# A change to a kernel

A Trainium2 kernel in raw Bass. Each change is traced through the code before it is run; then its result is given, and at the end why.

## The inputs

The reference program's inputs, by name, type and shape:

~~~text
x: float32 [8, 256, 128]
ctx_1024: float32 [8, 512, 128]
mask_1x1xSxS2_ff0: float32 [1, 1, 256, 512]
L0_xattn_Wq: float32 [128, 128]
L0_xattn_Wk: float32 [128, 128]
L0_xattn_Wv: float32 [128, 128]
L0_xattn_Wo: float32 [128, 128]
L0_ffn_gate_w: float32 [16, 128]
L0_ffn_bias_e: float32 [16]
L0_ffn_up_w: float32 [16, 64, 128]
L0_ffn_down_w: float32 [16, 128, 64]
L0_ffn_shared_up: float32 [256, 128]
L0_ffn_shared_down: float32 [128, 256]
L1_xattn_W: float32 [128, 256]
L1_xattn_b: float32 [128]
L1_ffn_w_router: float32 [128, 8]
L1_ffn_w_up: float32 [7, 128, 512]
L1_ffn_w_gate: float32 [7, 128, 512]
L1_ffn_w_down: float32 [7, 512, 128]
L1_ffn_ws_up: float32 [128, 512]
L1_ffn_ws_gate: float32 [128, 512]
L1_ffn_ws_down: float32 [512, 128]
L2_xattn_Wq: float32 [128, 128]
L2_xattn_bq: float32 [128]
L2_xattn_Aq: float32 [16, 128]
L2_xattn_Bq: float32 [128, 16]
L2_xattn_Wf: float32 [256, 128]
L2_xattn_bf: float32 [256]
L2_xattn_Af: float32 [16, 128]
L2_xattn_Bf: float32 [256, 16]
L2_xattn_Wp: float32 [128, 128]
L2_xattn_bp: float32 [128]
L2_xattn_Ap: float32 [16, 128]
L2_xattn_Bp: float32 [128, 16]
L2_ffn_gate: float32 [128, 8]
L2_ffn_experts_w1: float32 [8, 128, 512]
L2_ffn_experts_w2: float32 [8, 512, 128]
L2_ffn_experts_w3: float32 [8, 128, 512]
L3_xattn_Wq: float32 [128, 128]
L3_xattn_bq: float32 [128]
L3_xattn_Wk: float32 [128, 128]
L3_xattn_bk: float32 [128]
L3_xattn_Wv: float32 [128, 128]
L3_xattn_bv: float32 [128]
L3_xattn_Wo: float32 [128, 128]
L3_xattn_bo: float32 [128]
L3_ffn_expert_sel: float32 [64, 128]
L3_ffn_keys: float32 [64, 128, 128]
L3_ffn_values: float32 [64, 128, 128]
~~~

## The kernel

This version passes the check below. Parts that the changes do not touch are left out, as marked.

~~~python
from contextlib import ExitStack
import numpy as np
import concourse.bass as bass
from concourse import mybir
F32 = mybir.dt.float32
BF16 = mybir.dt.bfloat16
F16 = mybir.dt.float16
I32 = mybir.dt.int32
U32 = mybir.dt.uint32
ACT = mybir.ActivationFunctionType
ALU = mybir.AluOpType
AX = mybir.AxisListType
ds = bass.ds
P = 128
B = 8
# ... lines 16 to 24 left out
PARTS = 3
# ... lines 26 to 30 left out
E_GATED = 8
# ... lines 32 to 35 left out
REGION = N
TABLE3 = E3 * REGION + E3 * P
ZEROS = 2048
ZERO_PIECES = 17
ROUTED_SCALE = 2.5
L0_AT = E_GATED * GATED_COLS
ZERO_AT = L0_AT + 2 * 10 * P + 16
IOTA_AT, TRI_AT, PART_AT, BEFORE_AT, FIELD_AT, CONSTS = 0, 64, 192, 193, 209, 213
class Count:
    def __init__(self, eng, sem, base=0):
        self.eng, self.sem, self.base, self.n = eng, sem, base, 0
# ... lines 47 to 49 left out
    def wait(self):
        self.eng.wait_ge(self.sem, self.base + self.n)
# ... lines 52 to 54 left out
class Core:
    def __init__(self, nc, ctx):
        self.nc, self.ctx = nc, ctx
        self.used = []
        self.norms = 0
        self.x = self.sb("x", [P, NT + TPB, P], F32)
        self.xn = self.sb("xn", [P, NT, P], F32)
        self.xnT = self.sb("xnT", [P, N], F32)
        self.wa = self.sb("wa", [P, 64 * 256], F32)
        self.wb = self.sb("wb", [P, 8 * 1536], F32)
        self.ident = self.sb("ident", [P, P], F32)
        self.ident_bf = self.sb("ident_bf", [P, P], BF16)
        self.ones = self.sb("ones", [P, P], F32)
        self.stats = self.sb("stats", [P, NT + TPB, 6], F32)
        self.mean_var = self.sb("mean_var", [P, NT, 2], F32)
        self.std = self.sb("std", [P, NT], F32)
        self.rstd = self.sb("rstd", [P, NT], F32)
        self.shift = self.sb("shift", [P, NT], F32)
        self.ctx_sum = self.sb("ctx_sum", [P, B], F32)
        self.const = self.sb("const", [P, CONSTS], F32)
        self.w0_in, self.w1_in, self.w2_in, self.w3_in = (self.sem(f"w{n}_in") for n in range(4))
        self.rows_zero = self.sem("rows_zero")
        self.norm = {n: self.sem("norm_" + n) for n in ("stats", "var", "std", "by_dve", "by_act", "turned", "kept")}
        self.scattered, self.back_in = self.sem("scattered"), [self.sem(f"back_in{k}") for k in range(8)]
# ... lines 79 to 84 stand in the diff
        at = slice(tile, tile + 1) if isinstance(tile, int) else ds(tile, 1)
        return self.nc.vector.bn_stats(self.stats[:, at, :].rearrange("p o s -> p (o s)"), self.x[:, at, :].rearrange("p o d -> p (o d)"))
    def sb(self, name, shape, dt):
        return self.ctx.enter_context(self.nc.sbuf_tensor(name, shape, dt))
    def sem(self, name):
        return self.ctx.enter_context(self.nc.semaphore(name))
class Phase:
    def __init__(self, c, tag):
        self.c, self.tag, self.buffers, self.signals, self.sems = c, tag, ExitStack(), ExitStack(), []
    def __enter__(self):
        return self
    def sb(self, name, shape, dt):
        return self.buffers.enter_context(self.c.nc.sbuf_tensor(self.tag + name, shape, dt))
    def sem(self, name):
        s = self.signals.enter_context(self.c.nc.semaphore(self.tag + name))
        self.sems.append(s)
        return s
    def __exit__(self, *error):
        self.c.used.append(self)
        return self.buffers.__exit__(*error)
def zero_used(c, sp):
    numbers = sorted(s.num for phase in c.used for s in phase.sems)
    while numbers:
        first = last = numbers.pop(0)
        while numbers and numbers[0] == last + 1:
            last = numbers.pop(0)
        sp.sem_clear(range(first, last + 1))
# ... lines 112 to 115 left out
def need(eng, sem, n):
    if not isinstance(n, int) or n > 0:
        eng.wait_ge(sem, n)
def norm_phase(c, n):
# ... lines 120 to 122 left out
    by = {0: ("by_dve", 3), 1: ("by_dve", 3), 2: ("by_dve", 3), 3: ("by_act", 1)}
    def tiles_of(name):
        return [t for t in range(NT) if by[t % 4][0] == name]
    with nc.Block() as block:
# ... lines 127 to 144 left out
        def _(act):
# ... lines 146 to 148 left out
            for t in tiles_of("by_act"):
                nc.scalar.activation(c.xn[:, t, :], c.x[:, TPB + t, :], ACT.Identity, bias=c.shift[:, t:t + 1],
                                     scale=c.rstd[:, t:t + 1]).then_inc(c.norm["by_act"], 1)
            for q in range(QUADS):
                act.wait_ge(turned, QUADS * n + q + 1)
                nc.scalar.copy(c.xnT[:, 512 * q:512 * q + 512], c.bank[q][:, :]).then_inc(kept, 1)
        @block.tensor
        def _(pe):
            for t in range(NT):
                name, share = by[t % 4]
                pe.wait_ge(c.norm[name], share * (QUADS * n + t // 4) + (t % 4 if share == 3 else 0) + 1)
                last = nc.tensor.transpose(c.bank[t // 4][:, P * (t % 4):P * (t % 4) + P], c.xn[:, t, :], c.ident[:, :])
                if t % 4 == 3:
                    last.then_inc(turned, 1)
    release_used(c)
def background(c, layer, arg, sp, i):
    if layer == 0:
        cols, rows = L0_AT // 8, TABLE // 8
        sp.dma_start(c.wa[:, ds(cols * i, cols)], arg["f1_w"][:, ds(cols * i, cols)]).then_inc(c.w1_in, 16)
        zeros = c.wa[:, ZERO_AT:ZERO_AT + 1024].unsqueeze(1).to_broadcast([P, rows // 1024, 1024])
        sp.dma_start(c.rows_in[ds(rows * i, rows), :].rearrange("(p n r) d -> p n (r d)", p=P, r=8), zeros).then_inc(c.rows_zero, 16)
    else:
        if i < 2:
            cols = E_GATED * GATED_COLS // 8
            sp.wait_ge(c.rows3_zero, 16 * ZERO_PIECES)
            sp.dma_start(c.wb[:, cols * (6 + i):cols * (7 + i)], arg["f2_w"][:, cols * (6 + i):cols * (7 + i)]).then_inc(c.w2_in, 16)
        cols = 2 * P * E3 // 8
        sp.dma_start(c.wa[:, ds(cols * i, cols)], arg["f3_w"][:, ds(cols * i, cols)]).then_inc(c.w3_in, 16)
def attention_phase(c, layer, arg):
    nc = c.nc
    causal = layer == 2
    keys = 2 * P if causal else CTX
    kt_n = keys // P
    NA = NB = 1 if causal else 2
    SPAN = 384 if causal else 1024
    scale = float(D) ** -0.5
    tag = f"a{layer}_"
    with Phase(c, tag) as ph:
        sb, sem = ph.sb, ph.sem
        w = sb("w", [P, 4, P], F32)
        ctxT = sb("ctxT", [P, 2, keys], F32)
        k_full = sb("k_full", [P, keys], F32)
        q_full = sb("q_full", [P, TOK], F32)
        k_part = sb("k_part", [P, PARTS, keys], BF16)
        q_part = sb("q_part", [P, PARTS, TOK], BF16)
        KS = sb("KS", [P, 2, J, keys], BF16)
# ... lines 195 to 204 left out
        k_dram = nc.dram_tensor(tag + "k_dram", [2, SLOTS, P, keys], BF16)
        q_dram = nc.dram_tensor(tag + "q_dram", [2, SLOTS, P, TOK], BF16)
# ... lines 207 to 210 left out
            E = sb("E", [P, EBUFS, SPAN], F32)
# ... lines 212 to 237 left out
        loaded, mask_in = sem("loaded"), sem("mask_in")
# ... lines 239 to 257 left out
        def reach(eng, s, n):
            if n > 0:
                eng.wait_ge(s, n)
# ... lines 261 to 265 left out
        def q_slots(b, first, n):
            return q_dram[b % 2, first:first + n].rearrange("s r k -> r s k"), q_part[:, 0:n, :]
# ... lines 268 to 275 left out
        with nc.Block() as block:
            @block.sync
            def _(sp):
                def load_ctx(b):
                    sp.dma_start(ctxT[:, b % 2, :], arg["ctxT"][:, b, 0:keys]).then_inc(ctx_in[b % 2], 16)
                def k_out(b):
                    reach(sp, parts_k, b + 1)
                    for first, n, part in ((0, 3, 0), (3, 2, 1), (5, 1, 2)):
                        sp.dma_start(k_dram[b % 2, first:first + n].rearrange("s r k -> r s k"),
                                     k_part[:, part:part + 1, :].to_broadcast([P, n, keys])).then_inc(out_k, 16)
                def q_out(b):
                    reach(sp, parts_q, b + 1)
                    for first, n in ((0, 3), (3, 2), (5, 1)):
                        sp.dma_start(*q_slots(b, first, n)).then_inc(out_q, 16)
                def parts_out(b, first=False):
                    for g in range(2):
                        reach(sp, stack[b % 2][g], 64 * (b // 2))
                    if first:
# ... lines 294 to 313 left out
                if causal:
                    load_ctx(0)
                    sp.dma_start(w[:, :, :], arg["a2_w"]).then_inc(loaded, 16)
                    sp.dma_start(lora_a[:, :, :], arg["a2_lora_a"]).then_inc(loaded, 16)
                    sp.dma_start(lora_b[:, :, :], arg["a2_lora_b"]).then_inc(loaded, 16)
                    sp.dma_start(bias_qk[:, :], arg["a2_bias_qk"]).then_inc(loaded, 16)
                    sp.dma_start(bias_row[:, :, :], arg["a2_bias_row"]).then_inc(loaded, 16)
                    sp.dma_start(bias_v[:, :], arg["a2_bias_v"]).then_inc(loaded, 16)
                    load_ctx(1)
                else:
                    xs = arg["x"].rearrange("b (t p) d -> p (b t) d", p=P)
                    sp.dma_start(c.x[:, TPB:TPB + 4, :], xs[:, 0:4, :]).then_inc(x_in[0], 16)
                    sp.dma_start(w[:, :, :], arg["a0_w"]).then_inc(loaded, 16)
# ... lines 327 to 338 left out
                parts_out(1, first=True)
# ... lines 340 to 346 left out
                for i in range(B):
# ... lines 348 to 360 left out
                    background(c, layer, arg, sp, i)
# ... lines 362 to 463 left out
            def _(dve):
# ... lines 465 to 472 left out
                def normalise_x(tiles, n):
                    first, last = tiles[0], tiles[-1] + 1
# ... lines 475 to 477 left out
                    rstd = c.rstd[:, first:last]
                    nc.vector.tensor_scalar(rstd, c.mean_var[:, first:last, 1], EPS, None, ALU.add).then_inc(var, 1)
                    dve.wait_ge(std, n + 1)
                    nc.vector.reciprocal(rstd, c.std[:, first:last]).then_inc(var, 1)
# ... lines 482 to 583 left out
            def _(act):
# ... lines 585 to 594 left out
                def keep_k(b):
# ... lines 596 to 598 left out
                    bias = bias_qk[:, 1:2] if causal else 0.0
                    nc.scalar.activation(k_part[:, 0, :], misc[:, 0:keys], ACT.Identity, bias=bias)
                    nc.scalar.activation(k_full[:, :], misc[:, 0:keys], ACT.Identity, bias=bias).then_inc(full_k, 1)
                def keep_q(b, bank=misc):
# ... lines 603 to 605 left out
                    bias = bias_q[:, :] if causal else 0.0
                    nc.scalar.activation(q_part[:, 0, :], bank[:, 0:TOK], ACT.Identity, bias=bias, scale=scale)
                    nc.scalar.activation(q_full[:, :], bank[:, 0:TOK], ACT.Identity, bias=bias, scale=scale).then_inc(full_q, 1)
# ... lines 609 to 633 left out
                if causal:
                    act.wait_ge(loaded, LOADS)
                    nc.scalar.mul(bias_q[:, :], bias_qk[:, 0:1], scale).then_inc(bias_scaled, 1)
                    nc.scalar.activation(bias_vv[:, :], c.ident[:, :], ACT.Identity, bias=bias_v[:, :], scale=0.0).then_inc(bias_scaled, 1)
# ... lines 638 to 644 left out
                for first, n in ((0, 3), (3, 2), (5, 1)):
                    nc.scalar.dma_start(*q_slots(0, first, n)).then_inc(out_q, 16)
# ... lines 647 to 685 left out
            def _(pe):
# ... lines 687 to 736 left out
                def weigh_v(b, g, k):
# ... lines 738 to 743 left out
                    for m in range(4):
                        h = 4 * g + m
                        first = P * k if causal else 0
                        at = 2 * P * k if causal else TOK * k
                        last = nc.tensor.matmul(o_bank[G % 2][32 * m:32 * m + PVC, first:TOK], V[:, b % 2, k, h, :],
                                                E[:, h % EBUFS, at:at + TOK - first], start=(k == 0), stop=(k == kt_n - 1))
# ... lines 750 to 860 left out
                pe.wait_ge(loaded, LOADS)
# ... lines 862 to 880 left out
                project_q(1, b_bank[1])
                if causal:
                    pe.wait_ge(bias_scaled, 2)
                else:
                    pe.wait_ge(moved, 2)
                pe.wait_ge(full_q, 1)
                pe.wait_ge(setup, SETUP)
                if causal:
                    program(False)
                else:
                    masked = pe.value_load(any_mask_i[0:1, 0:1], min_val=0, max_val=1)
                    with pe.If(masked > 0):
                        program(True)
                    with pe.Else():
                        program(False)
        release_used(c)
CHUNK = 512
NC = N // CHUNK
# ... lines 899 to 909 stand in the diff
    order = list(range(weighted, tiles)) + list(range(weighted))
    RB = 3 if gate else 12
    r = ph.sb("relu", [P, RB, CHUNK], F32)
    prod = ph.sb("prod", [P, 2, CHUNK], F32)
    hT = hidden[:, 0:2 * tiles * CHUNK].rearrange("p (b i t) -> p b i t", b=2, i=tiles)
    up_bank, side_bank, down_bank = c.bank[0:2], c.bank[2:4], c.bank[4:6]
    sides = tiles if gate else weighted
    up_done, side_done, act_done, prod_done, h_done = (ph.sem(n) for n in ("up_done", "side_done", "act_done", "prod_done", "h_done"))
    down_done, x_done = ph.sem("down_done"), ph.sem("x_done")
    if gate:
        h_done = prod_done
    DOWN_AT = 1 if gate else 4
    X_AT = 3 if gate else 7
    def side_number(q, k):
        if gate:
            return tiles * q + k
        return None if order[k] >= weighted else weighted * q + k - (tiles - weighted)
    with nc.Block() as block:
        @block.sync
        def _(sp):
            router.loads(sp)
        @block.tensor
        def _(pe):
            def up_product(q, k):
                n, i = tiles * q + k, order[k]
                need(pe, act_done if not gate else prod_done, n - 1)
                rhs = c.xnT[:, CHUNK * (first + q):CHUNK * (first + q + 1)]
                nc.tensor.matmul(up_bank[n % 2][:, :], up[i], rhs, start=True, stop=True).then_inc(up_done, 1)
            def side_product(q, k):
# ... lines 939 to 941 left out
                rhs = c.xnT[:, CHUNK * (first + q):CHUNK * (first + q + 1)]
# ... lines 943 to 945 left out
                else:
                    lhsT, rows = router.scale_rows(i, q)
# ... lines 948 to 956 left out
            router.pe(pe)
            for q in range(chunks):
                if q == 0 and not gate:
                    for k in range(tiles):
                        up_product(q, k)
                    router.pe_weights(pe)
                for k in range(tiles):
                    if q or gate:
                        up_product(q, k)
                    side_product(q, k)
                    if k == DOWN_AT and q:
                        down_product(q - 1)
            down_product(chunks - 1)
        @block.scalar
        def _(act):
            router.act(act)
            for q in range(chunks):
                for k in range(tiles):
                    n = tiles * q + k
                    if gate:
                        act.wait_ge(side_done, n + 1)
                        need(act, h_done, n + 1 - RB)
                        nc.scalar.activation(r[:, n % RB, :], side_bank[n % 2][:, :], ACT.Silu).then_inc(act_done, 1)
                    else:
# ... lines 981 to 987 stand in the diff
        def _(dve):
            def add_to_x(q):
                dve.wait_ge(down_done, q + 1)
                xs = c.x[:, TPB + TPC * (first + q):TPB + TPC * (first + q + 1), :]
                nc.vector.tensor_tensor(xs, xs, down_bank[q % 2][:, :].rearrange("p (t d) -> p t d", t=TPC), ALU.add).then_inc(x_done, 1)
                if not gate:
                    dve.wait_ge(x_done, q + 1)
                    for t in range(TPC):
                        c.take_stats(TPB + TPC * (first + q) + t)
            router.dve(dve)
            for q in range(chunks):
                for k in range(tiles):
                    n, m = tiles * q + k, side_number(q, k)
                    if k == X_AT and q:
                        add_to_x(q - 1)
                    if m is None:
                        continue
                    dve.wait_ge(act_done, n + 1)
# ... lines 1006 to 1015 left out
            router.dve_last(dve)
        @block.gpsimd
        def _(pool):
            router.pool(pool)
            if not gate:
                for q in range(chunks):
                    for k in range(tiles):
                        n, m = tiles * q + k, side_number(q, k)
                        need(pool, down_done, q - 1)
                        if m is None:
                            pool.wait_ge(act_done, n + 1)
                            first = r[:, n % RB, :]
                        else:
                            pool.wait_ge(prod_done, m + 1)
                            first = prod[:, m % 2, :]
                        nc.gpsimd.tensor_tensor(hT[:, q % 2, order[k], :], first, r[:, n % RB, :], ALU.mult).then_inc(h_done, 1)
class Router0:
    def __init__(self, c, ph, arg):
        self.c, self.arg = c, arg
        self.w = c.wa[:, L0_AT + 2 * HID0 * P:L0_AT + 2 * HID0 * P + E0]
        sb = ph.sb
        self.bias = sb("bias", [P, E0], F32)
        self.spread_f = sb("spread_f", [PARTS * E0, 8 * P], F32)
        self.spread = sb("spread", [PARTS * E0, 8 * P], BF16)
        self.scores = sb("scores", [P, NT, E0], F32)
        self.sc = sb("sc", [P, NT, E0], F32)
        self.pair = sb("pair", [P, 6, NT * 4], F32)
        self.group = sb("group", [P, NT, 4], F32)
        self.beats = sb("beats", [P, 2, NT, 4, 4], F32)
        self.rank = sb("rank", [P, NT, 4], F32)
        self.masked = sb("masked", [P, NT, E0], F32)
        self.top = sb("top", [P, NT, 8], F32)
        self.at = sb("at", [P, NT, 8], U32)
        self.at_f = sb("at_f", [P, NT, 4], F32)
        self.hot = sb("hot", [P, NT, 4, E0], F32)
        self.weight = sb("weight", [P, NT, E0], F32)
        self.den = sb("den", [P, NT], F32)
        self.part = sb("part", [P, NT, PARTS, E0], BF16)
        self.partT = sb("partT", [PARTS * E0, N], BF16)
        self.loaded, self.logits, self.scored = ph.sem("r_loaded"), ph.sem("r_logits"), ph.sem("r_scored")
        self.step, self.ready = ph.sem("r_step"), ph.sem("r_ready")
        self.turned, self.kept, self.copied = ph.sem("r_turned"), ph.sem("r_kept"), ph.sem("r_copied")
# ... lines 1058 to 1063 stand in the diff
        for t in range(NT):
            last = nc.tensor.matmul(c.bank[7][:, E0 * t:E0 * t + E0], c.xnT[:, P * t:P * t + P], self.w, start=True, stop=True)
        last.then_inc(self.logits, 1)
    def pe_weights(self, pe):
        nc, c = self.c.nc, self.c
        pe.wait_ge(self.ready, 1)
        for t in range(NT):
            out = c.bank[6 + t // 8][:, :].bitcast(BF16)[0:PARTS * E0, P * (t % 8):P * (t % 8) + P]
            last = nc.tensor.transpose(out, self.part[:, t, :, :].rearrange("p m e -> p (m e)"), c.ident_bf[:, :])
            if t % 8 == 7:
                last.then_inc(self.turned, 1)
        pe.wait_ge(self.kept, 2)
        pe.wait_ge(self.copied, 1)
    def scale_rows(self, i, q):
        return self.spread[:, P * i:P * i + P], self.partT[:, CHUNK * q:CHUNK * q + CHUNK]
    def act(self, act):
# ... lines 1080 to 1090 stand in the diff
            act.wait_ge(self.turned, half + 1)
            nc.scalar.copy(self.partT[:, 1024 * half:1024 * half + 1024],
                           c.bank[6 + half][:, :].bitcast(BF16)[0:PARTS * E0, :]).then_inc(self.kept, 1)
    def dve_last(self, dve): pass
    def pool(self, pool):
        self.c.nc.gpsimd.memset(self.c.wb[:, 8 * 1536 - ZEROS:], 0.0).then_inc(self.c.zeros_set, 1)
        pool.wait_ge(self.loaded, 32)
        self.c.nc.gpsimd.tensor_copy(self.spread[:, :], self.spread_f[:, :]).then_inc(self.copied, 1)
    def dve(self, dve):
        nc, c = self.c.nc, self.c
        v = nc.vector
        step = Count(dve, self.step)
        dve.wait_ge(self.loaded, 32)
        dve.wait_ge(self.scored, 1)
        step.link(v.tensor_tensor(self.sc[:, :, :], self.scores[:, :, :], self.bias[:, :].unsqueeze(1).to_broadcast([P, NT, E0]), ALU.add))
        a, b, cc, d = (self.sc[:, :, :].rearrange("p t (g m) -> p (t g) m", g=4)[:, :, m] for m in range(4))
        hi1, lo1, hi2, lo2, both, rest = (self.pair[:, m, :] for m in range(6))
        step.add(v.tensor_tensor(hi1, a, b, ALU.max))
        step.add(v.tensor_tensor(lo1, a, b, ALU.min))
# ... lines 1110 to 1120 left out
        before = c.const[:, BEFORE_AT:BEFORE_AT + 16].rearrange("p (g h) -> p g h", g=4).unsqueeze(1).to_broadcast([P, NT, 4, 4])
# ... lines 1122 to 1139 left out
        weight = self.weight[:, :, :]
        step.link(v.tensor_tensor(weight, weight, self.scores[:, :, :], ALU.mult))
        step.link(v.tensor_reduce(self.den[:, :], weight, AX.X, ALU.add))
        step.link(v.tensor_scalar(self.den[:, :], self.den[:, :], 1e-20, None, ALU.add))
        step.link(v.reciprocal(self.den[:, :], self.den[:, :]))
        step.link(v.scalar_tensor_tensor(out=weight, in0=weight, scalar=ROUTED_SCALE, in1=self.den[:, :].unsqueeze(2).to_broadcast([P, NT, E0]),
                                         op0=ALU.mult, op1=ALU.mult))
        part = [self.part[:, :, m, :] for m in range(PARTS)]
        step.link(v.tensor_copy(part[0], weight))
        step.link(v.tensor_tensor(weight, weight, part[0], ALU.subtract))
        step.link(v.tensor_copy(part[1], weight))
        v.tensor_tensor(part[2], weight, part[1], ALU.subtract).then_inc(self.ready, 1)
def layer0_ffn(c, arg):
    with Phase(c, "f0_") as ph:
        router = Router0(c, ph, arg)
        up = [c.wa[:, L0_AT + P * i:L0_AT + P * i + P] for i in range(HID0)]
        down = [c.wa[:, L0_AT + P * (HID0 + i):L0_AT + P * (HID0 + i) + P] for i in range(HID0)]
        dense_block(c, ph, up, None, down, 8, router, c.wb)
# ... lines 1158 to 1182 stand in the diff
                pe.wait_ge(rows_ready, 1)
                for t in range(NT):
                    out = c.bank[t // 4][:, P * (t % 4):P * (t % 4) + P]
                    nc.tensor.matmul(out, c.xnT[:, P * t:P * t + P], w[:, 0, :], start=True, stop=False)
                    nc.tensor.matmul(out, one_hot[:, t // TPB, :], rows[:, :], start=False, stop=True).then_inc(out_done, 1)
            @block.scalar
            def _(act):
# ... lines 1190 to 1196 stand in the diff
                    dve.wait_ge(out_done, 4 * (q + 1))
                    xs = c.x[:, TPB + 4 * q:TPB + 4 * q + 4, :]
                    nc.vector.tensor_tensor(xs, xs, c.bank[q][:, :].rearrange("p (t d) -> p t d", t=4), ALU.add).then_inc(added, 1)
                    dve.wait_ge(added, q + 1)
                    for t in range(4):
                        c.take_stats(TPB + 4 * q + t)
class Beside:
    def __init__(self, c, pool, dve_last):
        self.c, self.pool, self.dve_last = c, pool, dve_last
    def pe(self, pe):
# ... lines 1207 to 1213 stand in the diff
        at = (E_GATED - 1) * GATED_COLS
        gate, up, down = ([c.wa[:, at + skip + P * i:at + skip + P * i + P] for i in range(4)] for skip in (0, HID, 2 * HID))
        dense_block(c, ph, up, gate, down, 0, Beside(c, pool, dve_last), c.wa[:, L0_AT:], first, chunks)
class Routes3:
    def __init__(self, c, ph, arg):
        self.c, self.arg, self.E, self.K, self.last = c, arg, E3, 4, E3 - 1
        sb, sem = ph.sb, ph.sem
        E, K = self.E, self.K
        self.w = sb("w_router", [P, E], F32)
        self.xT = sb("x_turned", [P, 2, TOK], F32)
        self.key = sb("key", [P, NT, E], F32)
        self.top = sb("top", [P, NT, 8], F32)
        self.at = sb("at", [P, NT, 8], U32)
        self.gate = sb("gate", [P, NT, K], F32)
        self.at_bf = sb("at_bf", [P, NT, K], BF16)
        self.iota_bf = sb("iota_bf", [P, E], BF16)
        self.hot = sb("hot", [P, NT, K, E], BF16)
        self.pair = sb("pair", [P, TPB, 2, E], BF16)
        self.chosen = sb("chosen", [P, 2, TPB, E], BF16)
        self.before = sb("before", [P, NT + 1, E], BF16)
# ... lines 1234 to 1253 left out
        self.loaded, self.step, self.const_bf = sem("r_loaded"), sem("r_step"), sem("r_const_bf")
# ... lines 1255 to 1262 left out
    def load(self, sp):
        sp.dma_start(self.w[:, :], self.arg["e3_router"]).then_inc(self.loaded, 16)
# ... lines 1265 to 1306 left out
    def pe_logits(self, pe, b):
        nc = self.c.nc
        pe.wait_ge(self.loaded, 16)
# ... lines 1310 to 1320 left out
        v, chain, at, E, K = self.c.nc.vector, self.chain, self.tiles(b), self.E, self.K
# ... lines 1322 to 1346 left out
    def pe_rank(self, pe, b):
        nc, out = self.c.nc, self.rank_bank[:, 0:TPB * self.E]
        pe.wait_ge(self.const_bf, 2)
        pe.wait_ge(self.picked, b + 1)
        need(pe, self.placed, b)
        nc.tensor.matmul(out, self.tri[:, :], self.chosen[:, b % 2, :, :].rearrange("p t e -> p (t e)"), start=True, stop=False)
        nc.tensor.matmul(out, self.ones_bf[:, :], self.before[:, TPB * b:TPB * b + TPB, :].rearrange("p t e -> p (t e)"),
                         start=False, stop=True).then_inc(self.ranked, 1)
    def dve_place(self, dve, b):
        v, chain, K = self.c.nc.vector, self.chain, self.K
        dve.wait_ge(self.ranked, b + 1)
        ranks = self.rank_bank[:, 0:TPB * self.E].rearrange("p (t e) -> p t e", t=TPB)
        v.tensor_tensor(self.place[:, :, :], ranks, self.region[:, :].unsqueeze(1).to_broadcast([P, TPB, self.E]), ALU.add).then_inc(self.placed, 1)
        dve.wait_ge(self.placed, b + 1)
        chain.link(v.tensor_tensor(self.spread[:, :, :, :], self.hot[:, self.tiles(b), :, :],
                                   self.place[:, :, :].unsqueeze(2).to_broadcast([P, TPB, K, self.E]), ALU.mult))
        at = slice(TPB * K * b, TPB * K * (b + 1))
        chain.link(v.tensor_reduce(self.pos_f[:, at].rearrange("p (t k) -> p t k", t=TPB), self.spread[:, :, :, :], AX.X, ALU.add))
        v.tensor_copy(self.pos[:, at], self.pos_f[:, at]).then_inc(self.pos_done, 1)
    def pool_scatter(self, pool, b):
        c, K = self.c, self.K
        if b == 0:
            pool.wait_ge(c.rows3_zero, 16 * ZERO_PIECES)
        pool.wait_ge(self.pos_done, b + 1)
        for t in range(TPB * b, TPB * b + TPB):
            for j in range(K):
                pool.indirect_dma_start(out=c.rows3[:, :], out_offset=bass.IndirectOffsetOnAxis(ap=self.pos[:, K * t + j:K * t + j + 1], axis=0),
                                        in_=c.xn[:, t, :], in_offset=None).then_inc(c.scattered, 16)
    def pe_count(self, pe):
        pe.wait_ge(self.picked, NT // TPB)
        self.c.nc.tensor.matmul(self.count_bank[:, 0:self.E], self.ones_bf[:, :], self.before[:, NT, :], start=True, stop=True).then_inc(self.counted, 1)
    def dve_table(self, dve):
        nc, c, v, chain, E, cum = self.c.nc, self.c, self.c.nc.vector, self.chain, self.E, self.cum
        dve.wait_ge(self.counted, 1)
        chain.link(v.tensor_scalar(self.tiles_i[:, :], self.count_bank[:, 0:E], float(P - 1), None, ALU.add))
        chain.link(v.tensor_scalar(self.tiles_i[:, :], self.tiles_i[:, :], 7, None, ALU.logical_shift_right))
        chain.add(v.tensor_copy(self.tiles_f[:, :], self.tiles_i[:, :]))
        chain.link(v.tensor_copy(cum[:, 0, :], self.tiles_i[:, :]))
        now, d = 0, 1
        while d < E:
            chain.add(v.tensor_copy(cum[:, 1 - now, 0:d], cum[:, now, 0:d]))
            chain.link(v.tensor_tensor(cum[:, 1 - now, d:], cum[:, now, d:], cum[:, now, 0:E - d], ALU.add))
            now, d = 1 - now, 2 * d
        self.ends = cum[:, now, :]
        part, table = c.const[:, PART_AT:PART_AT + 1], self.table_f
        chain.link(v.tensor_scalar(cum[:, 1 - now, :], cum[:, now, :], part, None, ALU.is_le))
# ... lines 1393 to 1396 left out
        chain.link(v.tensor_tensor(table[:, 2:3], part, table[:, 2:3], ALU.subtract))
# ... lines 1398 to 1414 left out
        v, chain, K, E = self.c.nc.vector, Count(dve, self.packing), self.K, self.E
# ... lines 1416 to 1424 left out
def layer3_attention(c, arg, routes):
    nc = c.nc
    KT = CTX // P
    with Phase(c, "a3_") as ph:
        sb, sem = ph.sb, ph.sem
# ... lines 1430 to 1443 left out
        loaded, biased = sem("loaded"), sem("biased")
# ... lines 1445 to 1453 left out
        with nc.Block() as block:
            @block.sync
            def _(sp):
                sp.dma_start(w[:, :, :], arg["a3_w"]).then_inc(loaded, 16)
                sp.dma_start(bias_qk[:, :], arg["a3_bias_qk"]).then_inc(loaded, 16)
                sp.dma_start(bias_vo[:, :, :], arg["a3_bias_vo"]).then_inc(loaded, 16)
# ... lines 1460 to 1467 left out
            def _(pe):
# ... lines 1469 to 1508 left out
                pe.wait_ge(loaded, 48)
# ... lines 1510 to 1533 left out
            def _(act):
                def project(b):
                    act.wait_ge(proj_k, b + 1)
                    need(act, logits, 2 * b - 2)
                    nc.scalar.activation(kT[:, b % 2, :], k_bank[:, :], ACT.Identity, bias=bias_qk[:, 1:2]).then_inc(full_k, 1)
                    act.wait_ge(proj_q, b + 1)
                    nc.scalar.activation(qT[:, b % 2, :], q_bank[:, 0:TOK], ACT.Identity, bias=bias_q[:, :], scale=scale).then_inc(full_q, 1)
                def exps(b):
                    for t in range(TPB):
# ... lines 1543 to 1545 left out
                        nc.scalar.activation(prob[:, b % 2, t, :], l_bank[t][:, :], ACT.Exp, bias=neg_max[:, b % 2, t:t + 1],
                                             accum_out=total[:, b % 2, t:t + 1]).then_inc(exp_done, 1)
                act.wait_ge(loaded, 48)
# ... lines 1549 to 1570 left out
            def _(dve):
# ... lines 1572 to 1590 left out
                dve.wait_ge(loaded, 48)
# ... lines 1592 to 1617 left out
            def _(pool):
                pool.wait_ge(loaded, 48)
# ... lines 1620 to 1623 left out
def layer3(c, arg):
    with Phase(c, "r3_") as ph:
        routes = Routes3(c, ph, arg)
        layer3_attention(c, arg, routes)
        experts_phase(c, 3, arg, routes)
class Experts:
    def __init__(self, layer):
        self.layer = layer
        self.gated = layer != 3
        self.E = E3 if layer == 3 else E_GATED
        self.K = {1: 1, 2: 2, 3: 4}[layer]
        self.last = self.E - 2 if layer == 1 else self.E - 1
        self.before = {1: 0, 2: NT, 3: 3 * NT}[layer]
        self.cols = GATED_COLS if self.gated else 2 * P
        self.tiles = N * self.K // P + self.E
        self.per_step = 1 if self.gated else 4
        self.steps = self.tiles // self.per_step
        assert self.steps % 4 == 0 and self.tiles * P <= TABLE and self.tiles <= P
def in_slots(nc, eng, T, slot, first=2):
    for k in range(first + 4):
        slot(0, k)
    with eng.Fori(4, T - 4, 4) as s:
        s = nc.s_assert_within(s, 4, T - 8, skip_runtime_bounds_check_because="the loop goes by fours")
        for k in range(first, first + 4):
            slot(s, k)
    for k in range(first, 6):
        slot(T - 4, k)
def experts_phase(c, layer, arg, routes=None):
    nc = c.nc
    m = Experts(layer)
    E, K, T, W = m.E, m.K, m.steps, m.per_step * P
    PER_SLOT = 16 if routes is None else 32
    weights, weights_in = (c.wb, c.w2_in) if layer == 2 else (c.wa, c.w1_in if layer == 1 else c.w3_in)
# ... lines 1657 to 1663 stand in the diff
            at_f = sb("at_f", [P, NT, K], F32)
            gate = sb("gate", [P, NT, K], F32)
            small = sb("small", [P, 2, NT], F32)
            at_bf = sb("at_bf", [P, NT, K], BF16)
            iota_bf = sb("iota_bf", [P, E], BF16)
            hot = sb("hot", [P, NT, K, E], BF16)
            chosen = sb("chosen", [P, NT, E], BF16)
            sums = sb("sums", [P, 2, NT + 1, E], BF16)
            tri = sb("tri", [P, P], BF16)
            ones_bf = sb("ones_bf", [P, P], BF16)
            tiles_i = sb("tiles_i", [P, E], I32)
            cum = sb("cum", [P, 3, E], F32)
            place = sb("place", [P, NT, E], F32)
            spread = sb("spread", [P, NT, K, E], F32)
            pos_f = sb("pos_f", [P, NT * K], F32)
            pos = sb("pos", [P, NT * K], I32)
            owner_f = sb("owner_f", [P, 2], F32)
            owner_row = sb("owner_row", [1, P], F32)
            owner_mix = sb("owner_mix", [1, P], F32)
# ... lines 1683 to 1691 left out
        BACK = 16 if layer == 1 else 8
        back = sb("back", [P, BACK, P], F32)
        rows_out = nc.dram_tensor(f"rows_out{layer}", [m.tiles * P, P], F32)
        loaded, logits_done, key_done, step_done = sem("loaded"), sem("logits_done"), sem("key_done"), sem("step_done")
# ... lines 1696 to 1710 left out
        def rows_at(eng, s, k, j):
            n = 4 * s + (4 * k + j)
            at = eng.value_load(routes.first_row[0:1, ds(n, 1)] if not isinstance(n, int) else routes.first_row[0:1, n:n + 1],
                                min_val=0, max_val=TABLE3 - P)
            return c.rows3[ds(at, P), :]
# ... lines 1716 to 1724 left out
        def gather(pool):
            for k in range(4):
                pool.wait_ge(stored[k], 16 * T // 4)
            for n in range(NT * K):
                need(pool, back_used, n - BACK + 1)
                pool.indirect_dma_start(out=back[:, n % BACK, :], out_offset=None, in_=rows_out[:, :],
                                        in_offset=bass.IndirectOffsetOnAxis(ap=pos[:, n:n + 1], axis=0)).then_inc(c.back_in[n % 8], 16)
        def combine(dve):
            for n in range(NT * K):
                dve.wait_ge(c.back_in[n % 8], 16 * ((m.before + (n if BACK == 8 else NT * K - 8 + n % 8)) // 8 + 1))
                xs_t = c.x[:, TPB + n // K, :]
                if n % K:
                    dve.wait_ge(back_used, n)
                nc.vector.scalar_tensor_tensor(out=xs_t, in0=back[:, n % BACK, :], scalar=gate[:, n // K, n % K:n % K + 1], in1=xs_t,
                                               op0=ALU.mult, op1=ALU.add).then_inc(back_used, 1)
                if n % K == 0 and n and layer != 3:
                    dve.wait_ge(back_used, n)
                    c.take_stats(TPB + n // K - 1)
            if layer != 3:
                dve.wait_ge(back_used, NT * K)
                c.take_stats(TPB + NT - 1)
        def route():
# ... lines 1747 to 1753 stand in the diff
                def _(pool):
                    if layer != 1:
# ... lines 1756 to 1762 stand in the diff
                    last.then_inc(logits_done, 1)
                    pe.wait_ge(const_bf, 2)
                    pe.wait_ge(sums_done, 1)
                    half = max(1, NT * E // 512)
                    per = NT // half
                    for b in range(half):
                        out = c.bank[2 + b][:, 0:per * E]
                        nc.tensor.matmul(out, tri[:, :], chosen[:, per * b:per * b + per, :].rearrange("p t e -> p (t e)"), start=True, stop=False)
                        nc.tensor.matmul(out, ones_bf[:, :], sums[:, 0, per * b:per * b + per, :].rearrange("p t e -> p (t e)"), start=False, stop=True)
# ... lines 1772 to 1779 stand in the diff
                        nc.scalar.activation(key[:, :, :], key[:, :, :], ACT.Exp).then_inc(key_done, 1)
                    if layer == 2:
                        act.wait_ge(gate_go, 1)
                        nc.scalar.activation(gate[:, :, 1], small[:, 0, :], ACT.Exp).then_inc(key_done, 1)
                @block.vector
                def _(dve):
                    v = nc.vector
                    step = Count(dve, step_done)
                    v.tensor_copy(tri[:, :], c.const[:, TRI_AT:TRI_AT + P]).then_inc(const_bf, 1)
                    v.memset(ones_bf[:, :], 1.0).then_inc(const_bf, 1)
                    step.add(v.tensor_copy(iota_bf[:, :], c.const[:, IOTA_AT:IOTA_AT + E]))
                    step.link(v.memset(sums[:, :, 0:1, :], 0.0))
                    dve.wait_ge(logits_done, 1)
                    if layer == 1:
                        logits = c.bank[0][:, 0:NT * E].rearrange("p (t e) -> p t e", t=NT)
                        wide = [P, NT, E]
                        step.link(v.tensor_reduce(small[:, 0, :], logits, AX.X, ALU.max))
                        step.add(v.tensor_tensor(key[:, :, :], logits, small[:, 0, :].unsqueeze(2).to_broadcast(wide), ALU.subtract))
# ... lines 1798 to 1806 left out
                    if layer == 2:
# ... lines 1808 to 1816 left out
                    if layer == 1:
# ... lines 1818 to 1852 left out
                    part = NT // 4
                    for g in range(4):
                        tiles = slice(part * g, part * g + part)
                        ranks = c.bank[2 + part * g // per][:, part * g % per * E:(part * g % per + part) * E]
                        step.link(v.tensor_tensor(place[:, tiles, :], ranks.rearrange("p (t e) -> p t e", t=part),
                                                  cum[:, 2:3, :].to_broadcast([P, part, E]), ALU.add))
                        step.link(v.tensor_tensor(spread[:, tiles, :, :], hot[:, tiles, :, :],
                                                  place[:, tiles, :].unsqueeze(2).to_broadcast([P, part, K, E]), ALU.mult))
                        at_pos = slice(part * K * g, part * K * (g + 1))
                        step.link(v.tensor_reduce(pos_f[:, at_pos].rearrange("p (t k) -> p t k", t=part), spread[:, tiles, :, :], AX.X, ALU.add))
# ... lines 1863 to 1867 left out
        if layer == 1:
            layer1_shared(c, "s1_", 0, NC // 2, scatter, lambda dve: None)
        with nc.Block() as block:
            @block.sync
            def _(sp):
# ... lines 1873 to 1879 left out
                def store(s, k):
                    sp.wait_ge(y_ready, s + k + 1)
                    sp.dma_start(rows_of(rows_out, s + k), columns(y, k)).then_inc(stored[k % 4], 16)
# ... lines 1883 to 1890 left out
                in_slots(nc, sp, T, slot, first=1)
            @block.gpsimd
            def _(pool):
# ... lines 1894 to 1900 left out
                if routes is not None:
# ... lines 1902 to 1904 left out
                    in_slots(nc, pool, T, slot, first=1)
                    pool.wait_ge(routes.packing, 16)
                if layer != 1:
# ... lines 1908 to 2034 left out
            def _(dve):
# ... lines 2036 to 2060 left out
                if layer != 1:
                    combine(dve)
        if layer == 1:
# ... lines 2064 to 2082 left out
def build(nc, arg, out, phases=ALL_PHASES):
# ... lines 2084 to 2096 left out
def laid_out(inputs):
# ... lines 2098 to 2120 left out
    o["e1_router"], o["e2_router"], o["e3_router"] = a["L1_ffn_w_router"], a["L2_ffn_gate"], a["L3_ffn_expert_sel"].T
    o["a1_w"] = np.stack([a["L1_xattn_W"][:, :P].T, a["L1_xattn_W"][:, P:].T])
    o["a1_bias"] = a["L1_xattn_b"][None]
    o["one_hot8"] = np.repeat(np.eye(B, dtype=np.float32)[:, :, None], P, axis=2)
# ... lines 2125 to 2130 left out
def kernel(**inputs):
# ... lines 2132 to 2135 left out
    arg = {k: nc.dram_tensor("in_" + k, v.shape, mybir.dt.from_np(v.dtype), kind="ExternalInput").ap() for k, v in arrays.items()}
    out = nc.dram_tensor("out", (B, TOK, P), F32, kind="ExternalOutput").ap()
# ... lines 2138 to 2140 left out
~~~

## The check

Each version is built for the chip and then run in the instruction-level simulator with its race detector on. The run must end, and the outputs must be finite and agree with the reference within bounds. A version can fail by a data race, a semaphore race, a deadlock, NaN or inf, wrong values, a read of memory that it has not written, or a refusal by the build. The simulator fills memory that was never written with NaN and refuses most reads of bytes that still belong to an earlier tile.

## Change 1, to the kernel above

~~~diff
--- before.py
+++ after.py
@@ -79,6 +79,9 @@
         self.rows_in = nc.dram_tensor("rows_in", [TABLE, P], F32)
         self.rows3, self.rows3_zero = nc.dram_tensor("rows3", [TABLE3, P], F32), self.sem("rows3_zero")
         self.zeros_set = self.sem("zeros_set")
+        self.a1_w, self.a1_bias = self.sb("a1_w", [P, 2, P], F32), self.sb("a1_bias", [1, P], F32)
+        self.a1_one_hot, self.e1_router = self.sb("a1_one_hot", [B, B, P], F32), self.sb("e1_router", [P, E_GATED], F32)
+        self.a1_in, self.e1_in = self.sem("a1_in"), self.sem("e1_in")
         self.wiping = False
         self.bank = [ctx.enter_context(nc.psum_tensor(f"bank{i}", [P, 512], F32)) for i in range(8)]
     def take_stats(self, tile):
@@ -899,11 +902,12 @@
 TPC = CHUNK // P
 E0 = 16
 HID0 = 8 + 2
-def zero_pieces(c, act, first, last):
+def zero_pieces(c, sp, first, last):
     part = TABLE3 // ZERO_PIECES
     zeros = c.wb[:, E_GATED * GATED_COLS - ZEROS:].unsqueeze(1).to_broadcast([P, part // ZEROS, ZEROS])
     for n in range(first, last):
-        act.dma_start(c.rows3[part * n:part * n + part, :].rearrange("(p n r) d -> p n (r d)", p=P, r=ZEROS // P), zeros).then_inc(c.rows3_zero, 16)
+        need(sp, c.rows3_zero, 16 * (n - 3))
+        sp.dma_start(c.rows3[part * n:part * n + part, :].rearrange("(p n r) d -> p n (r d)", p=P, r=ZEROS // P), zeros).then_inc(c.rows3_zero, 16)
 def dense_block(c, ph, up, gate, down, weighted, router, hidden, first=0, chunks=NC):
     nc = c.nc
     tiles = len(up)
@@ -981,7 +985,6 @@
                         act.wait_ge(up_done, n + 1)
                         need(act, h_done, n + 1 - RB)
                         nc.scalar.activation(r[:, n % RB, :], up_bank[n % 2][:, :], ACT.Relu).then_inc(act_done, 1)
-                    router.act_beside(act, n)
                 if q == 0 and not gate:
                     router.act_weights(act)
         @block.vector
@@ -1058,6 +1061,13 @@
     def loads(self, sp):
         sp.dma_start(self.bias[:, :], self.arg["f0_bias"]).then_inc(self.loaded, 16)
         sp.dma_start(self.spread_f[:, :], self.arg["spread0"]).then_inc(self.loaded, 16)
+        c = self.c
+        sp.dma_start(c.a1_w[:, :, :], self.arg["a1_w"].rearrange("n p d -> p n d")).then_inc(c.a1_in, 16)
+        sp.dma_start(c.a1_bias[:, :], self.arg["a1_bias"]).then_inc(c.a1_in, 16)
+        sp.dma_start(c.a1_one_hot[:, :, :], self.arg["one_hot8"]).then_inc(c.a1_in, 16)
+        sp.dma_start(c.e1_router[:, :], self.arg["e1_router"]).then_inc(c.e1_in, 16)
+        sp.wait_ge(c.zeros_set, 1)
+        zero_pieces(c, sp, 0, 12)
     def pe(self, pe):
         nc, c = self.c.nc, self.c
         pe.wait_ge(c.w0_in, 16)
@@ -1080,11 +1090,6 @@
         nc, c = self.c.nc, self.c
         act.wait_ge(self.logits, 1)
         nc.scalar.activation(self.scores[:, :, :], c.bank[7][:, 0:NT * E0].rearrange("p (t e) -> p t e", t=NT), ACT.Sigmoid).then_inc(self.scored, 1)
-    def act_beside(self, act, n):
-        if n == 0:
-            act.wait_ge(self.c.zeros_set, 1)
-        if n % 3 == 0:
-            zero_pieces(self.c, act, n // 3, n // 3 + 1)
     def act_weights(self, act):
         nc, c = self.c.nc, self.c
         for half in range(2):
@@ -1158,25 +1163,21 @@
 def layer1_attention(c, arg):
     nc = c.nc
     with Phase(c, "a1_") as ph:
-        w = ph.sb("w", [P, 2, P], F32)
-        bias = ph.sb("bias", [1, P], F32)
-        one_hot = ph.sb("one_hot", [B, B, P], F32)
+        w, bias, one_hot = c.a1_w, c.a1_bias, c.a1_one_hot
         mean = ph.sb("mean", [P, B], F32)
         rows = ph.sb("rows", [B, P], F32)
-        loaded, mean_ready, rows_out, rows_ready = (ph.sem(n) for n in ("loaded", "mean", "rows_out", "rows_ready"))
+        mean_ready, rows_out, rows_ready = (ph.sem(n) for n in ("mean", "rows_out", "rows_ready"))
         out_done, added = ph.sem("out_done"), ph.sem("added")
         with nc.Block() as block:
             @block.sync
             def _(sp):
-                sp.dma_start(w[:, :, :], arg["a1_w"].rearrange("n p d -> p n d")).then_inc(loaded, 16)
-                sp.dma_start(bias[:, :], arg["a1_bias"]).then_inc(loaded, 16)
-                sp.dma_start(one_hot[:, :, :], arg["one_hot8"]).then_inc(loaded, 16)
+                zero_pieces(c, sp, 12, 15)
                 cols = E_GATED * GATED_COLS // 8
                 for n in range(6):
                     sp.dma_start(c.wb[:, cols * n:cols * n + cols], arg["f2_w"][:, cols * n:cols * n + cols]).then_inc(c.w2_in, 16)
             @block.tensor
             def _(pe):
-                pe.wait_ge(loaded, 48)
+                pe.wait_ge(c.a1_in, 48)
                 pe.wait_ge(mean_ready, 1)
                 nc.tensor.matmul(c.bank[7][0:B, 0:P], mean[:, :], w[:, 1, :], start=True, stop=False)
                 nc.tensor.matmul(c.bank[7][0:B, 0:P], c.ones[0:1, 0:B], bias[:, :], start=False, stop=True).then_inc(rows_out, 1)
@@ -1190,7 +1191,6 @@
                 nc.scalar.mul(mean[:, :], c.ctx_sum[:, :], 1.0 / CTX).then_inc(mean_ready, 1)
                 act.wait_ge(rows_out, 1)
                 nc.scalar.copy(rows[:, :], c.bank[7][0:B, 0:P]).then_inc(rows_ready, 1)
-                zero_pieces(c, act, 14, 16)
             @block.vector
             def _(dve):
                 for q in range(NT // 4):
@@ -1207,7 +1207,6 @@
         pe.wait_ge(self.c.w1_in, 16 * 8)
     def loads(self, sp): pass
     def act(self, act): pass
-    def act_beside(self, act, n): pass
     def dve(self, dve): pass
 def layer1_shared(c, tag, first, chunks, pool, dve_last):
     with Phase(c, tag) as ph:
@@ -1657,7 +1656,7 @@
     with Phase(c, f"e{layer}_") as ph:
         sb, sem = ph.sb, ph.sem
         if routes is None:
-            w_router = sb("w_router", [P, E], F32)
+            w_router = sb("w_router", [P, E], F32) if layer != 1 else c.e1_router
             key = sb("key", [P, NT, E], F32)
             top = sb("top", [P, NT, 8], F32)
             at = sb("at", [P, NT, 8], U32)
@@ -1747,7 +1746,10 @@
             with nc.Block() as block:
                 @block.sync
                 def _(sp):
-                    sp.dma_start(w_router[:, :], arg[f"e{layer}_router"]).then_inc(loaded, 16)
+                    if layer == 1:
+                        zero_pieces(c, sp, 15, ZERO_PIECES)
+                    else:
+                        sp.dma_start(w_router[:, :], arg[f"e{layer}_router"]).then_inc(loaded, 16)
                     sp.wait_ge(owner_done, 1)
                     sp.dma_start(owner_row[:, :], owner_f[:, 1:2]).then_inc(owner_in, 16)
                 @block.gpsimd
@@ -1756,7 +1758,7 @@
                         scatter(pool)
                 @block.tensor
                 def _(pe):
-                    pe.wait_ge(loaded, 16)
+                    pe.wait_ge(c.e1_in if layer == 1 else loaded, 16)
                     for t in range(NT):
                         out = c.bank[t * E // 512][:, E * t % 512:E * t % 512 + E]
                         last = nc.tensor.matmul(out, c.xnT[:, P * t:P * t + P], w_router[:, :], start=True, stop=True)
@@ -1772,8 +1774,6 @@
                     nc.tensor.matmul(c.bank[4][:, 0:E], ones_bf[:, :], sums[:, 0, NT, :], start=True, stop=True).then_inc(counted, 1)
                 @block.scalar
                 def _(act):
-                    if layer == 1:
-                        zero_pieces(c, act, 16, ZERO_PIECES)
                     act.wait_ge(logits_done, 1)
                     if layer == 1:
                         act.wait_ge(step_done, 4)
~~~

### Trace

1. The diff in order.
   - `Core` gains `a1_w` [P,2,P], `a1_bias` [1,P], `a1_one_hot` [B,B,P], `e1_router` [P,8] in SBUF, and semaphores `a1_in`, `e1_in`.
   - `zero_pieces` issues from `sp` and gains `need(sp, c.rows3_zero, 16 * (n - 3))`.
   - `dense_block` loses `router.act_beside(act, n)`.
   - `Router0.loads` gains four loads, a wait on `zeros_set`, and pieces 0 to 11. `Router0.act_beside` goes.
   - `layer1_attention` uses the resident buffers, drops its loads, waits on `a1_in`, and issues pieces 12 to 14 from `sp`. The ACT pieces go.
   - `Beside.act_beside` goes.
   - `experts_phase` layer 1 takes `c.e1_router`, issues pieces 15 and 16 from `sp`, and waits on `e1_in`. Its ACT piece goes.

2. Space. `E_GATED` is 8, so the growth per partition is 1024 + 512 + 4096 + 32 = 5664 bytes, now held in every phase. The attention phase has `J`, `EBUFS` and several buffers left out, so its total cannot be formed. For the layer 0 FFN, the printed names (2 tokens tiles per batch, NT = 16) give `r` 12 × 2048 = 24576, `prod` 4096, and router buffers of roughly 26 KB, about 54 KB. The resident buffers are about 143 KB before the growth. That sums to about 203 KB, but some sizes are inferred from left-out constants. The usable size is about 208 KiB, so this phase holds.

3. Who writes the new operands before the first read? `a1_w`, `a1_bias` and `a1_one_hot` each add 16 to `a1_in`, total 48, and the tensor engine has `pe.wait_ge(c.a1_in, 48)`. That is the full total, so no single load can be missing. `e1_router` adds 16 to `e1_in`, and the route block waits for 16. Both semaphores belong to `Core`, so `zero_used`, which walks `phase.sems`, does not clear them. The shapes match the old ones: [P, E] with E = 8. These reads are closed.

4. Is the zero source ready? `router.pool` begins with the memset of `c.wb[:, 8 * 1536 - ZEROS:]` and increments `zeros_set`, with nothing in front of it. `sp.wait_ge(c.zeros_set, 1)` follows the bias and spread loads, which the pool and the vector engine need, so no cycle arises: those loads are already issued. The source is columns 10240 to 12287. The hidden buffer of layer 0 is 2 × 10 × 512 = 10240 columns, ending at 10239. No overlap.

5. Does anything overwrite the zeros while pieces are in flight? The `f2_w` loads in `layer1_attention` cover six blocks of 1536, ending at 9215. The last two blocks are loaded in `background` only after `sp.wait_ge(c.rows3_zero, 16 * ZERO_PIECES)`, that is 272. Closed by that line.

6. Piece count. 12 + 3 + 2 = 17 pieces: ranges 0..12, 12..15, 15..17. The total of 272 is reached. `pool_scatter` also waits for 272 before it touches `rows3`. Previously the pieces came from ACT at `n % 3 == 0` and in two later places; the only wait that went with them, `zeros_set`, has moved. ACT no longer touches `wb` zeros.

7. The new wait itself, by hand. For n = 0 to 3, `16 * (n - 3)` is not positive and `need` emits nothing, so pieces 0, 1, 2, 3 are issued back to back. For n = 4 the wait is `rows3_zero >= 16`. Four DMAs are then in flight, each adding 16 to this same semaphore. Which increment meets it?

8. The Trainium skill's page on DMA says completion is not FIFO per issuing engine, and that a semaphore is raised by up to 16 SDMA engines independently, so two DMAs in flight sharing one semaphore can meet a threshold with a mixture of increments. The value 16 can come from piece 0 alone, from piece 1 alone, or from parts of all four. Same queue order does not settle it. Pieces are of equal shape, yet nothing waits for piece 0 specifically.

9. A middle trip: n = 8 waits for 80, with eight pieces issued worth 128. Three whole pieces may be outstanding, and any five pieces' worth of counts passes. Last trips: n = 15 waits for 192 with 15 pieces issued (240), n = 16 waits for 208 with 16 issued (256). Every one is a partial threshold. The first pieces of the later blocks (n = 12, wait 144; n = 15) behave alike.

10. Does an ambiguous wait damage data? The destinations are disjoint slices `part * n`, and the source is only read. The wait is a throttle: it guards no bytes, so no memory race follows. The matter is a semaphore race only: a wait that different increments can meet.

11. Do neighbouring waits leave such partial values? `back_in` is eight semaphores indexed by `n % 8`, `stored[k % 4]` is four, and `ctx_in[b % 2]` and `x_in[0]` are split. `loaded` is waited at 48, or at `LOADS`, and `w1_in` at 16 × 8. The printed DMA waits take a full total or a semaphore split by slot. The new one has neither property, so those lines give it no cover.

12. Deadlock. Each wait is at least three pieces below what `sp` has already issued, so it always ends. In the route block `sp` then waits on `owner_done`, which does not depend on `sp` after `e1_in`. `loaded` is no longer incremented in layer 1. The one printed wait on it is switched to `e1_in`; other uses, if any, are in left-out lines. No hang is seen.

13. Weighing. Data paths, counts and source bytes close. The attention-phase space is unproven and a smaller risk. The first fault met is the wait for `rows3_zero >= 16` before piece 4 in `Router0.loads`, present on every schedule, with four increments of 16 able to meet it. The forecast is that the race detector reports a semaphore race there. The doubt is whether it treats DMAs of one queue as ordered, or passes a wait that protects nothing.

Verdict before the run: it fails with a semaphore race (chance of passing: 27 in 100).

### Result

The version failed with a semaphore race.

~~~text
SemaphoreRace: SP (I-9386) waits for semaphore $121 rows3_zero >= 16, which can be met by SP (I-9381) (incremented it to 16) and also by SP (I-9384) (incremented it to 64): on hardware the wait may pass after either.
~~~

## Trying a fix

Steps 7 to 9 found it: `need(sp, c.rows3_zero, 16 * (n - 3))` at `n = 4` is SP (I-9386) waiting for 16. SP (I-9381) is piece 0, raising the count to 16; SP (I-9384) is piece 3, raising it to 64. Either can meet it.

~~~diff
--- before.py
+++ after.py
@@ -907,5 +907,6 @@
     zeros = c.wb[:, E_GATED * GATED_COLS - ZEROS:].unsqueeze(1).to_broadcast([P, part // ZEROS, ZEROS])
     for n in range(first, last):
-        need(sp, c.rows3_zero, 16 * (n - 3))
+        if n % 4 == 0:
+            need(sp, c.rows3_zero, 16 * n)
         sp.dma_start(c.rows3[part * n:part * n + part, :].rearrange("(p n r) d -> p n (r d)", p=P, r=ZEROS // P), zeros).then_inc(c.rows3_zero, 16)
 def dense_block(c, ph, up, gate, down, weighted, router, hidden, first=0, chunks=NC):
~~~

The waits become 64, 128, 192 and 256 before pieces 4, 8, 12 and 16. Each is everything issued so far, and later increments come after the wait. At most four pieces stay in flight, across all three ranges, and 17 pieces still give 272. No wait can hang, since its pieces are already issued. No memory is added. A second fault in left-out code, hidden by this report, is the remaining risk. Chance of passing: 88 in 100.

The patched version passed the check.

The run confirms the repair in the simulator; the patched version was not run on a chip. The patch cures the fault: all four waits ask for the whole count issued so far. It gives up some overlap, since pieces 4, 8, 12 and 16 now wait until every earlier piece has landed, where the change meant to let three stay outstanding. The limit of four in flight is kept. The one edit serves all three ranges.

## Why change 1 failed

The rule comes from the message, and the Trainium skill's DMA page supports it: completion is not FIFO per issuing engine, and one semaphore shared by DMAs in flight can reach a threshold on a mixture of increments.

Only the checker objects. The partial waits guard no bytes: the destinations are disjoint, the source is only read, and the consumers wait for all 272. Before the change the pieces shared one semaphore too, but the printed waits on it asked only for the total, `16 * ZERO_PIECES`.

The trace in hindsight. The forecast made before the first run was right. Steps 7 and 8 decided it, and they hold. Recounted: the growth is 5664 bytes, n = 8 waits for 80 of 128, and n = 16 for 208 of 256.

Step 2 left the attention-phase space open. The patched version keeps the same new buffers and passes, so the result settles it. The failing run's message settles the doubt of step 13, whether DMAs of one queue are treated as ordered or a wait that protects nothing is let pass.

Step 12's claim that `owner_done` does not depend on `sp` rested on left-out lines. The patched version keeps that order and ends.

To carry over. When a throttle is added to a run of DMAs that share one completion semaphore, check whether each wait asks for the full count issued on it so far. If it asks for less, each increment that it does not count must be ordered after the wait, or after the increments that it counts. Otherwise the increments of other DMAs already in flight can meet it, even on one queue and even where the wait guards no bytes.
